# A change to a kernel

A Trainium2 kernel in raw Bass. Each change is traced through the code before it is run; then its result is given, and at the end why.

## The inputs

From the reference program:

~~~python
kernel_name = 'mk_flamingo_gated_d2_seqx_r2_4098f0'
~~~

The reference program's inputs, by name, type and shape:

~~~text
x: float32 [8, 100, 512]
ctx_1024: float32 [8, 722, 512]
mask_Bx1xSxS2_ik0: int32 [8, 1, 100, 722]
g_xattn: float32 [2]
g_ffn: float32 [2]
L0_xattn_w_q: float32 [512, 512]
L0_xattn_b_q: float32 [512]
L0_xattn_w_k: float32 [512, 512]
L0_xattn_b_k: float32 [512]
L0_xattn_w_v: float32 [512, 512]
L0_xattn_b_v: float32 [512]
L0_xattn_w_out: float32 [512, 512]
L0_xattn_b_out: float32 [512]
L0_ffn_gate_w: float32 [512, 64]
L0_ffn_shared_gate_w: float32 [512, 1]
L0_ffn_shared_gate_up_w: float32 [512, 2048]
L0_ffn_shared_down_w: float32 [1024, 512]
L0_ffn_expert_gate_up_w: float32 [64, 512, 512]
L0_ffn_expert_down_w: float32 [64, 256, 512]
L1_xattn_Wq: float32 [512, 512]
L1_xattn_bq: float32 [512]
L1_xattn_Wk: float32 [512, 512]
L1_xattn_bk: float32 [512]
L1_xattn_Wv: float32 [512, 512]
L1_xattn_bv: float32 [512]
L1_xattn_Wo: float32 [512, 512]
L1_xattn_bo: float32 [512]
L1_ffn_gate_w: float32 [512, 8]
L1_ffn_gate_b: float32 [8]
L1_ffn_sh_w1: float32 [512, 2048]
L1_ffn_sh_b1: float32 [2048]
L1_ffn_sh_w2: float32 [2048, 512]
L1_ffn_sh_b2: float32 [512]
L1_ffn_ew1: float32 [8, 512, 2048]
L1_ffn_eb1: float32 [8, 2048]
L1_ffn_ew2: float32 [8, 2048, 512]
L1_ffn_eb2: float32 [8, 512]
~~~

## The kernel

This version passes the check below. Parts that the changes do not touch are left out, as marked.

~~~python
import numpy as np
import concourse.bass as bass
from concourse import mybir
from contextlib import ExitStack
F32 = mybir.dt.float32
F32R = mybir.dt.float32r
I32 = mybir.dt.int32
U32 = mybir.dt.uint32
ALU = mybir.AluOpType
ACT = mybir.ActivationFunctionType
AX = mybir.AxisListType
P = 128
B, S, D = 8, 100, 512
SK = 722
H, DH = 16, 32
DC = D // P
HPC = P // DH
T = B * S
# ... lines 19 to 26 left out
E0, K0, CAP, I0, IS0 = 64, 8, 256, 256, 1024
E1, K1, I1 = 8, 2, 2048
TILES0 = (T * K0 + E0 * P) // P
# ... lines 30 to 36 left out
RING = 6
# ... lines 38 to 41 left out
PARTS = ((0, 0), (0, 1), (1, 0))
# ... lines 43 to 63 left out
def layer_norm(nc, env, loads, inputs=None):
    with ExitStack() as cx:
        def sb(n, s):
            return cx.enter_context(nc.sbuf_tensor(env.name(n), s, F32))
        def sem(n):
            return env.semaphore(n)
# ... lines 70 to 81 left out
        with nc.Block() as block:
# ... lines 83 to 128 left out
            def _(sp):
                if inputs:
                    x_rows, g_attention, g_ffn = inputs
                    sp.dma_start(env.gate[:, 0:2], g_attention.broadcast_to([P, 2])).then_inc(gate_in, 16)
                    sp.dma_start(env.gate[:, 2:4], g_ffn.broadcast_to([P, 2])).then_inc(gate_in, 16)
# ... lines 134 to 137 left out
def attention(nc, env, layer, masked, w_q, b_q, w_k, b_k, w_v, b_v, w_o, b_o):
    with ExitStack() as cx:
        def sb(n, s, dt=F32):
            return cx.enter_context(nc.sbuf_tensor(env.name(n), s, dt))
        def sem(n):
            return env.semaphore(n)
# ... lines 144 to 150 left out
        NS = len(SPLIT)
        high_ready, low_ready = sem("high_ready"), sem("low_ready")
        with ExitStack() as cq:
# ... lines 154 to 172 left out
            with nc.Block() as block:
                @block.sync
                def _(sp):
                    if ahead:
                        sp.dma_start(bq[:, :], b_q).then_inc(wq_in, 16)
                    sp.dma_start(bo[:, :], b_o.broadcast_to([S, D])).then_inc(bo_in, 16)
# ... lines 179 to 210 left out
                def _(dve):
                    dve.wait_ge(wq_in, 16 if ahead else 32)
                    for n in range(2 * DC):
# ... lines 214 to 221 left out
                        if not ahead and 4 <= n < 4 + NS:
                            k0, k1 = SPLIT[n - 4]
                            dve.wait_ge(high_ready, n - 3)
                            dve.tensor_tensor(ctx[1][:, :, k0:k1], first_raw[:, :, k0:k1],
                                              ctx[0][:, :, k0:k1].bitcast(F32), ALU.subtract).then_inc(low_ready, 1)
                if not ahead:
                    @block.scalar
                    def _(act):
                        for n, (raw_w, w) in enumerate(((wk_raw, wk), (wv_raw, wv))):
                            act.wait_ge(kv_in[n], 16)
                            act.activation(w[0][:, :, :], raw_w[:, :, :], ACT.Copy).then_inc(high_done, 1)
# ... lines 233 to 240 left out
        qb = [[sb(f"qb{p}{part}", [P, DC, S], F32R) for part in ("_high", "_low")] for p in range(2)]
# ... lines 242 to 357 left out
        def split_high(act, part):
            k0, k1 = SPLIT[part]
            act.activation(ctx[0][:, :, k0:k1], raw[:, :, k0:k1], ACT.Copy).then_inc(high_ready, 1)
        def split_low(dve, b, part):
            k0, k1 = SPLIT[part]
            dve.wait_ge(high_ready, b * NS + part + 1)
            dve.tensor_tensor(ctx[1][:, :, k0:k1], raw[:, :, k0:k1], ctx[0][:, :, k0:k1].bitcast(F32), ALU.subtract)\
                .then_inc(low_ready, 1)
# ... lines 366 to 368 left out
        with nc.Block() as block:
            @block.sync
            def _(sp):
                if masked:
                    sp.dma_start(madd[0][:, :].bitcast(I32), env.mask[0]).then_inc(mask_in[0], 16)
                sp.dma_start(raw, env.ctxT[1]).then_inc(ctx_in, 16)
                if masked:
                    sp.dma_start(madd[1][:, :].bitcast(I32), env.mask[1]).then_inc(mask_in[1], 16)
# ... lines 377 to 389 left out
                for t in range(B):
                    sp.wait_ge(xn_done, t + 1)
                    sp.dma_start(env.xn_rows[t * S:(t + 1) * S, :], xn[:, t, :]).then_inc(env.rows_out, 16)
            @block.gpsimd
            def _(pool):
# ... lines 395 to 397 left out
                def prepare(b, p, turn):
# ... lines 399 to 411 left out
                    pool.tensor_tensor(low, src, high.bitcast(F32), ALU.subtract).then_inc(q_ready, 1)
# ... lines 413 to 543 left out
            def _(dve):
# ... lines 545 to 562 left out
                def segments_apart(b, g):
# ... lines 564 to 567 left out
                    dve.tensor_tensor(apart[:, g, :, :], least[:, g, :].unsqueeze(1).broadcast_to([S, 2, HPC]),
                                      less_max[:, g, :, :], ALU.subtract).then_inc(apart_done, 1)
# ... lines 570 to 589 left out
                def layer_norm_of(t0, t1):
                    part = 1 if t0 else 0
# ... lines 592 to 597 left out
                    dve.wait_ge(var_done, t1 + part)
                    dve.tensor_scalar(stats[:, t0:t1, 0], mv[:, t0:t1, 1], EPS, None, ALU.add).then_inc(var_done, 1)
                    dve.wait_ge(std_done, part + 1)
                    dve.reciprocal(rstd[:, t0:t1], std[:, t0:t1]).then_inc(rstd_done, 1)
                    dve.wait_ge(rstd_done, part + 1)
                    for t in range(t0, t1):
                        dve.tensor_scalar(xn[:, t, :], x[:, t, :], mv[:, t, 0:1], rstd[:, t:t + 1],
                                          ALU.subtract, ALU.mult).then_inc(xn_done, 1)
# ... lines 606 to 699 left out
            def _(act):
                def turned(b, g, j):
                    act.wait_ge(pv_mm, b * NG + g + 1)
                    for half in range(2):
                        act.wait_ge(t_mm, 2 * (b * H + g * HPC + j) + half + 1)
                        act.activation(pTs[:, g % 2, j, 3 * half:3 * half + 3, :].rearrange("k c q -> k (c q)"),
                                       pt[:, half, 0:3 * S], ACT.Copy).then_inc(t_out, 1)
# ... lines 707 to 722 left out
                def next_high(b, part):
                    act.wait_ge(ctx_in, b * 16)
                    act.wait_ge(piece_mm, b * NPIECE + (PIECES.index(LAST_READER[part]) + 1 - NPIECE))
# ... lines 726 to 793 left out
                def roots(t0, t1, part):
                    act.wait_ge(var_done, t1 + part + 1)
                    act.activation(std[:, t0:t1], stats[:, t0:t1, 0], ACT.Sqrt).then_inc(std_done, 1)
                roots(0, B - 1, 0)
                for t in range(B):
# ... lines 799 to 801 left out
                    act.activation(xnT[:, :, t * S:(t + 1) * S],
                                   ps[t % HPC][:, 0:DC * S].rearrange("p (c q) -> p c q", c=DC), ACT.Copy).then_inc(xn_copied, 1)
def dense_and_route(nc, env, layer, E, K, gate_b, b_up, w_down, b_down):
    swiglu = layer == 0
# ... lines 806 to 808 left out
    with ExitStack() as cx:
        def sb(n, s, dt=F32):
            return cx.enter_context(nc.sbuf_tensor(env.name(n), s, dt))
        def sem(n):
            return env.semaphore(n)
        def pb(n, s):
            return cx.enter_context(nc.psum_tensor(env.name(n), s, F32))
        xnT, acc, wg, wu = env.xnT, env.acc_tiles, env.wg, env.wu
        UPW = 2 * IS0 if swiglu else I1
        def before_it(*shapes, dt=F32R):
            with ExitStack() as later:
                return [later.enter_context(nc.sbuf_tensor(env.name("after"), s, dt)) for s in shapes]
# ... lines 821 to 839 left out
        ones, before = sb("ones", [P, P]), sb("before", [P, P])
# ... lines 841 to 843 left out
        NS = slots // P
# ... lines 845 to 862 left out
                second, *env.xg_first = [later.enter_context(nc.sbuf_tensor(env.name("after"), s, dt)) for s, dt in (
                    ([P, K, 3, NS], F32R), ([P, D], F32), ([P, D], F32))]
# ... lines 865 to 872 left out
        if not swiglu:
            table = unused[0:NS, :, :]
        slot_at = sb("slot_at", [P, G, K], I32 if swiglu else U32)
        gate_in, up_in, small_in = env.gate_in, env.up_in, sem("small_in")
        NM = 2 if swiglu else 1
# ... lines 878 to 880 left out
        xs, ws = env.xs, [env.ws[0:2], [env.ws[2], sb("ws1_low", [P, DC, NM, P], F32R)]]
        x_high, x_low, w_high, w_low = sem("x_high"), sem("x_low"), sem("w_high"), sem("w_low")
# ... lines 883 to 887 left out
        NT = TILES0 if swiglu else TILES1 + AHEAD1
# ... lines 889 to 899 left out
        texp, tcount = sb("texp", [1, NT]), sb("tcount", [1, 1])
# ... lines 901 to 918 left out
        env.x_in = [sem(f"x_in{p}") for p in range(2 if swiglu else 1)]
        shapes_ready, rows_back, env.sum_begun = sem("shapes_ready"), sem("rows_back"), sem("sum_begun")
# ... lines 921 to 930 left out
        with nc.Block() as block:
            @block.sync
            def _(sp):
                if not swiglu:
                    sp.dma_start(b1[:, :], b_up).then_inc(small_in, 16)
                    sp.dma_start(gb[:, :], gate_b.broadcast_to([P, E])).then_inc(small_in, 16)
                    sp.dma_start(rowb[:, :], b_down.broadcast_to([P, D])).then_inc(small_in, 16)
# ... lines 938 to 944 left out
                if not swiglu:
                    sp.wait_ge(env.rows_out, 16 * B)
# ... lines 947 to 950 left out
                if NDH > 1:
                    sp.wait_ge(w_low, FC)
# ... lines 953 to 970 left out
                if swiglu:
                    sp.wait_ge(up_mm, NP_)
                    for n in range(RING):
                        sp.dma_start(env.ring[:, n, :, :], env.w_expert[n]).then_inc(env.ring_in[n], 16)
                for t in range(G):
                    begin_sum(t)
                sp.wait_ge(env.rows_out, 16 * B)
            @block.gpsimd
            def _(pool):
# ... lines 980 to 1012 left out
                pool.iota(tile_i[:, :], pattern=[[1, NT]], base=0, channel_multiplier=0).then_inc(const_done, 1)
                def split_low(f):
                    pool.wait_ge(w_high, f + 1)
                    pool.sem_inc(passed, 1)
                    pool.tensor_tensor(ws[f % 2][1][:, :, :, :], wu_by_chunk[:, :, :, f * P:(f + 1) * P],
                                       ws[f % 2][0][:, :, :, :].bitcast(F32), ALU.subtract).then_inc(w_low, 1)
                    pool.wait_ge(w_low, f + 1)
                    pool.sem_inc(passed, 1)
# ... lines 1021 to 1054 left out
                if swiglu:
# ... lines 1056 to 1063 left out
                    pool.wait_ge(env.rows_out, 16 * B)
# ... lines 1065 to 1079 left out
                if not swiglu:
                    pool.wait_ge(env.rows_out, 16 * B)
# ... lines 1082 to 1086 left out
            def _(pe):
# ... lines 1088 to 1098 left out
                for n in range(NP_):
# ... lines 1100 to 1117 left out
                    if f < LOWS_BY_POOL:
                        pe.wait_ge(w_low, f + 1)
# ... lines 1120 to 1168 left out
            def _(act):
                act.wait_ge(up_in, 16)
                def split_high(f):
                    if f >= 2:
                        act.wait_ge(up_mm, 2 * f - 2)
                    act.activation(ws[f % 2][0][:, :, :, :], wu_by_chunk[:, :, :, f * P:(f + 1) * P], ACT.Copy)\
                        .then_inc(w_high, 1)
                split_high(0)
                for half in range(2):
                    at = slice(half * TH, (half + 1) * TH)
                    act.activation(xs[0][:, :, at], xnT[:, :, at], ACT.Copy).then_inc(x_high, 1)
                    act.wait_ge(logit_rows, half + 1)
                    act.activation(logitT[:, at], pg[half][0:EX, 0:TH], ACT.Copy).then_inc(logit_rows_out, 1)
# ... lines 1182 to 1186 left out
                def high_of_hidden(n):
                    f, at = n // 2, slice(n % 2 * TH, (n % 2 + 1) * TH)
                    act.wait_ge(up_out, n + 1)
                    act.activation(hidden_high(f)[:, at], hT[:, f, at], ACT.Copy).then_inc(down_high, 1)
# ... lines 1191 to 1196 left out
                for n in range(NP_):
                    f, half = n // 2, n % 2
                    act.wait_ge(up_mm, n + 1)
                    if swiglu:
# ... lines 1201 to 1205 left out
                        act.activation(up[n % 2][:, :], pu[n % 2][:, 0:TH], ACT.Copy).then_inc(up_out, 1)
                    else:
# ... lines 1208 to 1214 left out
                        if n == NP_ - 4:
                            act.wait_ge(w_low, FC)
# ... lines 1217 to 1229 left out
                if swiglu:
                    act.wait_ge(sig_ready, 1)
                    act.wait_ge(env.rows_out, 16 * B)
# ... lines 1233 to 1245 left out
            def _(dve):
                steps = [0]
                def link(ins):
                    steps[0] += 1
                    ins.then_inc(route_step, 1)
                    dve.wait_ge(route_step, steps[0])
                def over_experts(a):
                    return a.unsqueeze(2).broadcast_to([P, G, E])
                for half in range(2):
                    at = slice(half * TH, (half + 1) * TH)
                    dve.wait_ge(x_high, half + 1)
# ... lines 1257 to 1289 left out
                part, n, at = eq[:, :, :, :].rearrange("s t k e -> s t (k e)"), K, 0
                while n > 1:
# ... lines 1292 to 1295 left out
                    part, at = half_sum, at + G * n * E
# ... lines 1297 to 1333 left out
                if swiglu:
# ... lines 1335 to 1341 left out
                    dve.tensor_tensor(weight_low[:, :, :], weight[:, :, :], weight_high[:, :, :].bitcast(F32),
                                      ALU.subtract).then_inc(slots_ready, 1)
# ... lines 1344 to 1347 left out
                if swiglu:
                    for n in range(BY_POOL, NP_):
                        f, half = n // 2, n % 2
                        if half == 0 and f + 1 < FC:
                            late = f + 1
                            dve.wait_ge(w_high, late + 1)
# ... lines 1354 to 1360 left out
                else:
# ... lines 1362 to 1365 left out
                    def low_of_hidden(n, count):
                        f, at = n // 2, slice(n % 2 * TH, (n % 2 + 1) * TH)
                        dve.wait_ge(down_high, count)
                        dve.tensor_tensor(hidden_low[:, f, at], hT[:, f, at], hidden_high(f)[:, at].bitcast(F32), ALU.subtract)\
                            .then_inc(down_low, 1)
                    def low_of_weights(hf, m, count):
                        dve.wait_ge(down_high, count)
                        for f in (2 * m, 2 * m + 1):
                            last = dve.tensor_tensor(down_low_of[hf][:, f, :], wd[hf][:, f, :],
                                                     down_high_of(hf, f).bitcast(F32), ALU.subtract)
# ... lines 1376 to 1380 left out
                    made = NLOW // 2
                def look_up(r):
                    link(dve.tensor_tensor(by_tile[:, :, :],
                                           tile_n[:, r:r + NR].unsqueeze(2).broadcast_to([1, NR, E]),
                                           ends[0:1, :].unsqueeze(1).broadcast_to([1, NR, E]), ALU.is_ge))
                    link(dve.tensor_reduce(texp[:, r:r + NR], by_tile[:, :, :], AX.X, ALU.add))
                def tile_tables():
# ... lines 1388 to 1393 stand in the diff
                        link(dve.tensor_tensor(by_turn, texp[:, :].unsqueeze(2).broadcast_to([1, NT, turns]),
                                               ring_n[:, :].unsqueeze(1).broadcast_to([1, NT, turns]), ALU.is_ge))
                        link(dve.tensor_reduce(turn_of[:, :], by_turn, AX.X, ALU.add))
# ... lines 1397 to 1402 stand in the diff
                    link(dve.tensor_reduce(tcount[:, :], texp[:, 0:NT // step], AX.X, ALU.add))
                    link(dve.tensor_copy(env.tile_count[:, 0:1], tcount[:, :]))
                    link(dve.tensor_scalar(tcount[:, :], tcount[:, :], -1.0, None, ALU.add))
                    link(dve.tensor_copy(env.tile_count[:, 1:2], tcount[:, :]))
                    link(dve.tensor_copy(env.tile_ends[:, 0:E], ends[0:1, :]))
                def slot_ones(t):
                    if t >= 2:
                        dve.wait_ge(slot_mm, t - 1)
                    dve.tensor_tensor(at_row[t % 2][:, :, :], row_n[:, :].unsqueeze(1).broadcast_to([P, K, P]),
                                      slot_row[:, t, :].unsqueeze(2).broadcast_to([P, K, P]), ALU.is_equal)\
                        .then_inc(row_done, 1)
                    dve.tensor_tensor(at_tile[t % 2][:, :, 1, :], column_n[:, :].unsqueeze(1).broadcast_to([P, K, NS]),
                                      slot_tile[:, t, :].unsqueeze(2).broadcast_to([P, K, NS]), ALU.is_equal)\
# ... lines 1416 to 1423 left out
                for n in range(NDH * G):
# ... lines 1425 to 1452 left out
                    if n == NT // NR:
# ... lines 1454 to 1463 left out
def experts_swiglu(nc, env, w_expert):
    with ExitStack() as cx:
        def sb(n, s, dt=F32):
            return cx.enter_context(nc.sbuf_tensor(env.name(n), s, dt))
        def sem(n):
            return env.semaphore(n)
        def pb(n, s):
            return cx.enter_context(nc.psum_tensor(env.name(n), s, F32))
        ident = env.ident
        FI = I0 // P
        ring = env.ring
# ... lines 1475 to 1485 stand in the diff
        ring_in, w_ready = env.ring_in, sem("w_ready")
        x_in = env.x_in
        added, sum_at_ready = [sem(f"added{p}") for p in range(2)], sem("sum_at_ready")
        index_ready, passed = sem("index_ready"), sem("passed")
        x_mm, x_ready, gu_mm, silu_done, h_ready = sem("x_mm"), sem("x_ready"), sem("gu_mm"), sem("silu_done"), sem("h_ready")
        h_mm, hT_ready, d_mm, y_ready = sem("h_mm"), sem("hT_ready"), sem("d_mm"), sem("y_ready")
        x_clear = sem("x_clear")
        raw_in, rest_in = [sem(f"raw_in{n}") for n in range(3)], sem("rest_in")
        ctx_high, w_high, ahead_low = sem("ctx_high"), sem("w_high"), sem("ahead_low")
        env.early_banks = [pb(f"pk{n}", [P, 512]) for n in range(EARLY)]
        def last_pair_of(engine):
# ... lines 1497 to 1502 stand in the diff
                def load(e, n):
                    sp.dma_start(ring[:, n, :, :], w_expert[bass.ds(e, 1), :, :, :].rearrange("a p c n -> (a p) c n"))\
                        .then_inc(ring_in[n], 16)
                def arrived(n, turn):
                    sp.wait_ge(ring_in[n], turn * 16 + 16)
                    sp.sem_inc(w_ready, 1)
                def replace(turn, n):
                    ahead = n + 2
                    arrived(ahead % RING, turn - 1 + ahead // RING)
                    e = turn * RING + (n - RING)
                    at = slice(e, e + 1) if isinstance(e, int) else bass.ds(e, 1)
                    ended = sp.value_load(env.tile_ends[0:1, at], min_val=1, max_val=TILES0)
                    sp.wait_ge(d_mm, ended)
                    load(turn * RING + n, n)
                for n in range(2):
                    arrived(n, 0)
                turns, rest = E0 // RING, E0 % RING
                with sp.Fori(1, turns) as turn:
                    for n in range(RING):
                        replace(turn, n)
                for n in range(rest):
                    replace(turns, n)
                for e in range(E0 - RING + 2, E0):
                    arrived(e % RING, e // RING)
# ... lines 1527 to 1532 stand in the diff
            @block.gpsimd
            def _(pool):
                n_pairs = pairs_of(pool)
                for p in range(2):
                    pool.memset(xg[p][:, :], 0.0).then_inc(x_clear, 1)
                pool.wait_ge(x_clear, 2)
                def fetch(t, p):
                    at = slice(t, t + 1) if isinstance(t, int) else bass.ds(t, 1)
# ... lines 1541 to 1543 left out
                    pool.indirect_dma_start(
                        out=xg[p][:, :], out_offset=None, in_=env.xn_rows[:, :],
                        in_offset=bass.IndirectOffsetOnAxis(ap=index_now[p][:, 0:1], axis=0),
                        bounds_check=T - 1, oob_is_err=False).then_inc(x_in[p], 16)
                def fetch_next(i, p):
                    pool.wait_ge(x_mm, i * 2 + (p - 1))
# ... lines 1550 to 1578 left out
                with pool.Fori(3, n_pairs + 1) as i:
# ... lines 1580 to 1585 left out
                for p in range(2):
                    pool.wait_ge(added[p], n_pairs * 16)
                    pool.sem_inc(passed, 1)
                    pool.wait_ge(x_in[p], n_pairs * 16 + 16)
                    pool.sem_inc(passed, 1)
            @block.tensor
            def _(pe):
                n_pairs = pairs_of(pe)
                def rows_turned(p, arrived, rows=xg):
                    pe.wait_ge(x_in[p], arrived)
# ... lines 1596 to 1616 stand in the diff
                    for f in range(FI):
# ... lines 1618 to 1624 stand in the diff
                        last = pe.matmul(pd[p][:, :], hT[p][:, f, :], wdn[f], start=f == 0, stop=f == FI - 1)
                    last.then_inc(d_mm, 1)
                def tile(t, i, p, first):
                    gate_up(t, p, lambda: None if first else hidden_turned(t - 1, 1 - p))
                    rows_turned(1 - p, (i + p) * 16 + 16, env.xg_first if first else xg)
                    if not first:
                        down(t - 1, 1 - p)
# ... lines 1632 to 1634 left out
                with pe.Fori(1, n_pairs) as i:
                    tile(i * 2, i, 0, False)
                    tile(i * 2 + 1, i, 1, False)
                hidden_turned(n_pairs * 2 - 1, 1)
                down(n_pairs * 2 - 1, 1)
# ... lines 1640 to 1643 left out
            def _(act):
                n_pairs = pairs_of(act)
                act.sem_inc(y_ready, 2)
                def row_out(t, i, p, first=False):
                    act.wait_ge(d_mm, t + 1)
                    if not first:
                        act.wait_ge(added[p], i * 16)
                    at = slice(t, t + 1) if isinstance(t, int) else bass.ds(t, 1)
                    act.activation(y[p][:, :], pd[p][:, :], ACT.Copy, scale=env.slot_weight[:, at]).then_inc(y_ready, 1)
# ... lines 1653 to 1669 stand in the diff
                    act.activation(env.mid_first[0][:, :, k0:k1], env.raw_ahead[2][:, :, k0:k1], ACT.Copy)\
# ... lines 1671 to 1685 stand in the diff
                def hidden_out(t, p):
                    dve.wait_ge(h_mm, t + 1)
                    dve.tensor_copy(hT[p][:, :, :], ph[:, 0:FI, :]).then_inc(hT_ready, 1)
# ... lines 1689 to 1697 stand in the diff
                    tile(i * 2, 0, False)
                    tile(i * 2 + 1, 1, False)
                hidden_out(n_pairs * 2 - 1, 1)
                for n, (k0, k1) in enumerate(SPLIT):
                    dve.wait_ge(ctx_high, n + 1)
                    dve.tensor_tensor(env.mid_first[1][:, :, k0:k1], env.raw_ahead[2][:, :, k0:k1],
                                      env.mid_first[0][:, :, k0:k1].bitcast(F32), ALU.subtract).then_inc(ahead_low, 1)
                for n in range(2):
                    dve.wait_ge(w_high, n + 1)
                    dve.tensor_tensor(env.wide_first[2 * n + 1][:, :, :], env.raw_ahead[n][:, :, :],
                                      env.wide_first[2 * n][:, :, :].bitcast(F32), ALU.subtract).then_inc(ahead_low, 1)
def experts_gelu(nc, env, w_chunks, b_up, b_down):
    with ExitStack() as cx:
        def sb(n, s, dt=F32):
            return cx.enter_context(nc.sbuf_tensor(env.name(n), s, dt))
        def sem(n):
            return env.semaphore(n)
        def pb(n, s):
            return cx.enter_context(nc.psum_tensor(env.name(n), s, F32))
        ident = env.ident
        NQ = I1 // 512
# ... lines 1719 to 1724 left out
        xT = [sb(f"xT{part}", [P, DC, P], F32R) for part in ("_high", "_low")]
        WS, WS_DOWN = (0, 1, 2, 1), {1: 0, 2: 2}
        ws = [[sb(f"ws{n}{part}", [P, 4, 512], F32R) for part in ("_high", "_low")] for n in range(3)]
        x_high = sem("x_high")
        w_high, w_low = [sem(f"w_high{q}") for q in range(NQ)], [sem(f"w_low{q}") for q in range(NQ)]
# ... lines 1730 to 1732 left out
        hs = [sb(f"hs{part}", [P, 2, FQ, P], F32R) for part in ("_high", "_low")]
# ... lines 1734 to 1736 left out
        px = pb("px", [P, DC, P])
# ... lines 1738 to 1744 left out
        x_mm, x_ready, biased, h_ready = sem("x_mm"), sem("x_ready"), sem("biased"), sem("h_ready")
# ... lines 1746 to 1754 left out
        with nc.Block() as block:
# ... lines 1756 to 1778 left out
            def _(pool):
                n_tiles = tiles_of(pool)
                def fetch(t):
# ... lines 1782 to 1785 left out
                    pool.indirect_dma_start(
                        out=xg[:, :], out_offset=None, in_=env.xn_rows[:, :],
                        in_offset=bass.IndirectOffsetOnAxis(ap=index_now[:, 0:1], axis=0)).then_inc(x_in, 16)
# ... lines 1789 to 1802 left out
                def fetch_next(t):
                    pool.wait_ge(x_mm, t)
# ... lines 1805 to 1819 left out
            def _(pe):
                n_tiles = tiles_of(pe)
                pe.sem_inc(down_mm, NQ)
                def rows_turned(t):
# ... lines 1824 to 1826 left out
                    last.then_inc(x_mm, 1)
                rows_turned(0)
                with pe.Fori(0, n_tiles) as t:
                    e = expert_of(pe, t)
                    def up(q):
                        pe.wait_ge(w_low[q], t + 2)
# ... lines 1833 to 1863 left out
                    pe.wait_ge(x_ready, t + 1)
# ... lines 1865 to 1878 left out
            def _(act):
                n_tiles = tiles_of(act)
                def split_high(t, q, e):
                    act.wait_ge(w_in[q], e * 16 + 16)
                    act.activation(ws[WS[q]][0][:, :, :], w[q][:, :, :], ACT.Copy).then_inc(w_high[q], 1)
                def split_down_high(t, q, e):
                    act.wait_ge(w_in[NQ + q], e * 16 + 16)
                    act.activation(ws[WS_DOWN[q]][0][:, :, :], w[NQ + q][:, :, :], ACT.Copy).then_inc(d_high[q], 1)
                def x_high_out(t):
                    act.wait_ge(x_mm, t + 1)
                    act.activation(xT[0][:, :, :], px[:, :, :], ACT.Copy).then_inc(x_high, 1)
# ... lines 1890 to 1893 left out
                with act.Fori(0, n_tiles) as t:
# ... lines 1895 to 1904 left out
                    def hidden_out(q):
                        act.wait_ge(h_mm, t * NQ + q + 1)
                        dst, ready = (hs[0], hs_high) if q in WS_DOWN else (hT, hT_ready)
                        act.activation(dst[:, q // 2], ph[q % 2][:, :, :], ACT.Copy).then_inc(ready, 1)
# ... lines 1909 to 1930 left out
            def _(dve):
# ... lines 1932 to 1934 left out
                for q in range(NQ):
                    dve.sem_inc(w_low[q], 1)
                for q in WS_DOWN:
                    dve.sem_inc(d_low[q], 1)
                def split_low(t, q):
                    dve.wait_ge(w_high[q], t + 1)
                    dve.tensor_tensor(ws[WS[q]][1][:, :, :], w[q][:, :, :], ws[WS[q]][0][:, :, :].bitcast(F32),
                                      ALU.subtract).then_inc(w_low[q], 1)
                def split_down_low(t, q):
                    parts = ws[WS_DOWN[q]]
                    dve.wait_ge(d_high[q], t + 1)
                    dve.tensor_tensor(parts[1][:, :, :], w[NQ + q][:, :, :], parts[0][:, :, :].bitcast(F32),
                                      ALU.subtract).then_inc(d_low[q], 1)
                def x_low_out(t):
                    dve.wait_ge(x_high, t + 1)
                    dve.tensor_tensor(xT[1][:, :, :], px[:, :, :], xT[0][:, :, :].bitcast(F32), ALU.subtract)\
                        .then_inc(x_ready, 1)
# ... lines 1952 to 1991 left out
def combine_and_normalise(nc, env):
    with ExitStack() as cx:
        def sb(n, s, dt=F32):
            return cx.enter_context(nc.sbuf_tensor(env.name(n), s, dt))
        def sem(n):
            return env.semaphore(n)
# ... lines 1998 to 2016 left out
        with nc.Block() as block:
            @block.sync
            def _(sp):
                for t in range(B):
                    for part, sums in zip(moe, env.moe_sum):
                        sp.dma_start(part[:, t, :], sums[t * S:(t + 1) * S, :]).then_inc(sums_in[t], 16)
# ... lines 2023 to 2037 left out
            def _(act):
# ... lines 2039 to 2041 left out
                for i, what in enumerate(MADE_AHEAD):
# ... lines 2043 to 2050 left out
                    else:
                        act.activation(v0[:, what[1], :], bank_of(what)[:, :], ACT.Copy).then_inc(v_out, 1)
                for t in range(B):
                    act.wait_ge(turned, t + 1)
                    act.activation(xnT[:, :, t * S:(t + 1) * S], pT[t % 2][:, :, :], ACT.Copy).then_inc(copied, 1)
            @block.vector
            def _(dve):
                def keys_low(n):
                    g, (k0, k1) = K_AHEAD[n][1], SEG[K_AHEAD[n][2]]
                    dve.wait_ge(k_high, n + 1)
                    dve.scalar_tensor_tensor(out=kT[1][:, g, k0:k1], in0=bank_of(K_AHEAD[n])[:, 0:k1 - k0],
                                             scalar=bk[:, g:g + 1], in1=kT[0][:, g, k0:k1].bitcast(F32),
                                             op0=ALU.add, op1=ALU.subtract).then_inc(k_out, 1)
# ... lines 2064 to 2077 left out
                for t in range(B):
                    dve.tensor_scalar(xn[:, t, :], x[:, t, :], mv[:, t, 0:1], rstd[:, t:t + 1],
                                      ALU.subtract, ALU.mult).then_inc(xn_done, 1)
                keys_low(6)
                keys_low(7)
def program(nc, a, out):
    env = Env()
# ... lines 2085 to 2088 left out
    env.name = name
    held = []
    def semaphore(n):
        held.append(nc.alloc_semaphore(name(n)))
        return held[-1]
    env.semaphore = semaphore
# ... lines 2095 to 2098 left out
    env.ctxT, env.mask = a["ctxT"], a["mask"]
    env.xn_rows = nc.dram_tensor("xn_rows", [TOKEN_ROWS, D], F32).ap()
    env.moe_sums = [nc.dram_tensor(f"moe_sum{n}", [MOE_ROWS, D], F32).ap() for n in range(2)]
    env.x_rows = nc.dram_tensor("x_rows", [T, D], F32).ap()
    slot_table = nc.dram_tensor("slot_table", [SLOTS1 + G * P * K1, 2], F32).ap()
    with ExitStack() as cx:
        def sb(n, s, dt=F32):
            return cx.enter_context(nc.sbuf_tensor(n, s, dt))
        with nc.sbuf_tensor("hidden_high", [P, 8, T], F32R) as hidden_high, nc.sbuf_tensor("last_high", [P, 1, D], F32R) as last_high:
            env.hidden_high, env.last_high = hidden_high, last_high
        with nc.sbuf_tensor("x_tiles", [P, G, D], F32) as x_tiles:
            env.x_tiles = x_tiles
        env.x = sb("x", [S, B, D])
        with nc.sbuf_tensor("after_xnT", [P, K0, 3, SLOTS0 // P], F32R) as after_xnT:
            env.after_xnT = [after_xnT]
        env.xnT, env.ident = sb("xnT", [P, DC, T]), sb("ident", [P, P])
        env.gate = sb("gate", [P, 4])
        env.inputs = (a["x"], a["g_xattn"], a["g_ffn"])
        def first(side, *shapes):
            with ExitStack() as cx:
                return [cx.enter_context(nc.sbuf_tensor(name("first"), s, dt, side=side)) for s, dt in shapes]
        env.mid_first = first("left", *[([P, DC, SK], F32R)] * 2)
        weights = [([P, DC, D], F32R)] * 4
        attends = first("right", *weights, ([P, DC, D], F32), ([P, DC, T], F32), ([P, KC, D], F32),
                        ([P, DC, S], F32), *[([S, SK], F32)] * 2)
        env.wide_first, env.wide_later = attends[0:4], attends[4:]
        kept = first("left", ([P, 2 * DC * SK], F32), *[([P, DC], F32)] * 3, ([P, KC, D], F32),
                     ([P, 2, HPC, KC, S], F32), *[([P, DC, SK], F32R)] * 2, *[([P, DC, D], F32)] * 2, ([P, DC, SK], F32))
        env.kT, env.raw_ahead = kept[6:8], kept[8:11]
        env.wq_ahead, env.bk_ahead = first("left", ([P, 2 * DC * SK + 5232], F32), ([P, DC, D], F32), ([P, DC], F32))[1:]
        env.kv_ahead = [a[f"l1_{n}"] for n in ("wk", "wv", "bk", "wq")]
        def attend(layer):
            pre = f"l{layer}_"
            attention(nc, env, layer, layer == 0, *(a[pre + n] for n in ("wq", "bq", "wk", "bk", "wv", "bv", "wo", "bo")))
# ... lines 2133 to 2141 stand in the diff
            env.slot_token, env.slot_weight = table("slot_token", [P, SLOTS0 // P], U32), table("slot_weight", [P, SLOTS0 // P])
        def layer_of(layer, dense_args, experts):
            EX = E0 + 1 if layer == 0 else E1
            NM = 2 if layer == 0 else 1
            env.wu, *rest = first("right", ([P, DC, 2048], F32), *[([P, DC, T], F32R)] * 2, *[([P, DC, NM, P], F32R)] * 3,
                                 ([P, G, EX - 1 if layer == 0 else EX], F32R))
            env.xs, env.ws, env.chosen_r = rest[0:2], rest[2:5], rest[5]
# ... lines 2149 to 2151 left out
            with nc.sbuf_tensor(f"mid{layer}", [P, 2 * DC * SK], F32) as mid, ExitStack() as held_here:
                env.mid = mid
                env.xn, env.acc_tiles = (mid[rows, 0:n * D].rearrange("s (t n) -> s t n", n=D)
                                         for rows, n in ((slice(0, S), B), (slice(0, P), G)))
# ... lines 2156 to 2165 left out
                env.gate_in, env.up_in, env.rows_out = semaphore("gate_in"), semaphore("up_in"), semaphore("rows_out")
                pre = f"l{layer}_"
                env.gate_w, env.w_up = a[pre + "gate"], a[pre + "up"]
                with ExitStack() as until_experts:
                    right = held_here if layer == 0 else until_experts
                    env.ring = right.enter_context(nc.sbuf_tensor(f"ring{layer}", [P, RING, DC + I0 // P, D], F32, side="right"))
                    if layer == 0:
                        env.ring_in = [semaphore(f"ring_in{n}") for n in range(RING)]
# ... lines 2174 to 2180 left out
        env.moe_sum, env.w_expert = env.moe_sums[0:2], a["l0_ew"]
        layer_of(0, (E0, K0, None, None, a["l0_down"], None), lambda: experts_swiglu(nc, env, a["l0_ew"]))
        env.slot_table, env.moe_sum = slot_table, [out.rearrange("b s n -> (b s) n")]
        layer_of(1, (E1, K1, a["l1_gate_b"], a["l1_up_b"], a["l1_down"], a["l1_down_b"]),
                 lambda: experts_gelu(nc, env, a["l1_ew"], a["l1_eb1"], a["l1_eb2"]))
def lay_out(i):
# ... lines 2187 to 2193 left out
    def row(b):
# ... lines 2195 to 2228 left out
~~~

## The check

Each version is built for the chip and then run in the instruction-level simulator with its race detector on. The run must end, and the outputs must be finite and agree with the reference within bounds. A version can fail by a data race, a semaphore race, a deadlock, NaN or inf, wrong values, a read of memory that it has not written, or a refusal by the build. The simulator fills memory that was never written with NaN and refuses most reads of bytes that still belong to an earlier tile.

## Change 1, to the kernel above

~~~diff
--- before.py
+++ after.py
@@ -1388,6 +1388,8 @@
                     link(dve.tensor_scalar(texp[:, :], texp[:, :], float(E - 1), None, ALU.min))
                     link(dve.tensor_copy(env.tile_expert[:, 0:NT], texp[:, :]))
                     if swiglu:
+                        link(dve.tensor_copy(env.tile_expert[:, NT:NT + 2], texp[:, NT - 1:NT].broadcast_to([1, 2])))
+                    if swiglu:
                         turns = E // RING
                         by_turn = by_tile[:, :, :].rearrange("a r e -> a (r e)")[:, 0:NT * turns]                            .rearrange("a (t n) -> a t n", n=turns)
                         link(dve.tensor_copy(ring_n[:, :], ring_i[:, :]))
@@ -1397,6 +1399,7 @@
                         link(dve.scalar_tensor_tensor(out=texp[:, :], in0=turn_of[:, :], scalar=-float(RING),
                                                       in1=texp[:, :], op0=ALU.mult, op1=ALU.add))
                         link(dve.tensor_copy(env.tile_buffer[:, 0:NT], texp[:, :]))
+                        link(dve.tensor_copy(env.tile_buffer[:, NT:NT + 2], texp[:, NT - 1:NT].broadcast_to([1, 2])))
                     step = 2 if swiglu else 1
                     evens = tile_n[:, :].rearrange("a (n s) -> a n s", s=step)[:, :, 0]
                     link(dve.tensor_scalar(texp[:, 0:NT // step], evens, ends[0:1, E - 1:E], None, ALU.is_lt))
@@ -1475,11 +1478,13 @@
         index_now = [sb(f"index_now{p}", [P, 1], U32) for p in range(2)]
         sum_at = [sb(f"sum_at{p}", [P, 1], U32) for p in range(2)]
         xg = [sb(f"xg{p}", [P, D]) for p in range(2)]
-        xT = [sb(f"xT{p}", [P, DC, P]) for p in range(2)]
+        xT = [sb(f"xT{part}", [P, DC, P], F32R) for part in ("_high", "_low")]
         sg = [sb(f"sg{p}", [P, I0]) for p in range(2)]
         h = [sb(f"h{p}", [P, I0]) for p in range(2)]
         hT = [sb(f"hT{p}", [P, FI, P]) for p in range(2)]
         y = [sb(f"y{p}", [P, D]) for p in range(2)]
+        ws = [[sb(f"ws{p}{part}", [P, DC, 2 * I0], F32R) for part in ("_high", "_low")] for p in range(2)]
+        x_high, w_high, w_low = sem("x_high"), sem("w_high"), sem("w_low")
         px, ph = pb("px", [P, DC, P]), pb("ph", [P, 4, P])
         pgu = [pb(f"pgu{p}", [P, 2 * I0]) for p in range(2)]
         pd = [pb(f"pd{p}", [P, D]) for p in range(2)]
@@ -1497,6 +1502,10 @@
             return engine.value_load(env.tile_count[0:1, 1:2], min_val=MIN_PAIRS0 - 1, max_val=TILES0 // 2 - 1)
         def pairs_of(engine):
             return engine.value_load(env.tile_count[0:1, 0:1], min_val=MIN_PAIRS0, max_val=TILES0 // 2)
+        def gate_up_weights(engine, t):
+            at = slice(t, t + 1) if isinstance(t, int) else bass.ds(t, 1)
+            place = engine.value_load(env.tile_buffer[0:1, at], min_val=0, max_val=RING - 1)
+            return ring[:, bass.ds(place, 1), 0:DC, :].rearrange("p a c n -> p (a c) n")
         with nc.Block() as block:
             @block.sync
             def _(sp):
@@ -1527,6 +1536,10 @@
                 for n, (there, src) in enumerate(((env.raw_ahead[2], env.ctxT[0]), (env.raw_ahead[0], env.kv_ahead[0]),
                                                   (env.raw_ahead[1], env.kv_ahead[1]))):
                     sp.dma_start(there[:, :, :], src).then_inc(raw_in[n], 16)
+                n_pairs = pairs_of(sp)
+                sp.wait_ge(gu_mm, n_pairs * 2)
+                sp.wait_ge(w_high, n_pairs * 2 + 2)
+                sp.wait_ge(w_low, n_pairs * 2 + 1)
                 sp.dma_start(env.bk_ahead[:, :], env.kv_ahead[2]).then_inc(rest_in, 16)
                 sp.dma_start(env.wq_ahead[:, :, :], env.kv_ahead[3]).then_inc(rest_in, 16)
                 sp.wait_ge(rest_in, 32)
@@ -1596,21 +1609,20 @@
                     for c in range(DC):
                         last = pe.transpose(px[:, c, :], rows[p][:, c * P:(c + 1) * P], ident[:, :])
                     last.then_inc(x_mm, 1)
-                def weights(t, row):
+                def down_weights(t):
                     at = slice(t, t + 1) if isinstance(t, int) else bass.ds(t, 1)
                     place = pe.value_load(env.tile_buffer[0:1, at], min_val=0, max_val=RING - 1)
-                    return [ring[:, bass.ds(place, 1), row + n, :].rearrange("p a n -> p (a n)")
-                            for n in range(DC if row == 0 else FI)]
+                    return [ring[:, bass.ds(place, 1), DC + n, :].rearrange("p a n -> p (a n)") for n in range(FI)]
                 def gate_up(t, p, between):
-                    at = slice(t, t + 1) if isinstance(t, int) else bass.ds(t, 1)
-                    e = pe.value_load(env.tile_expert[0:1, at], min_val=0, max_val=E0 - 1)
-                    wgu = weights(t, 0)
-                    pe.wait_ge(w_ready, e + 1)
+                    pe.wait_ge(w_low, t + 1)
                     pe.wait_ge(x_ready, t + 1)
                     for c in range(DC):
                         if c == DC // 2:
                             between()
-                        last = pe.matmul(pgu[p][:, :], xT[p][:, c, :], wgu[c], start=c == 0, stop=c == DC - 1)
+                        for i, j in PARTS:
+                            last = pe.matmul(pgu[p][:, :], xT[i][:, c, :], ws[p][j][:, c, :],
+                                             start=c == 0 and (i, j) == PARTS[0],
+                                             stop=c == DC - 1 and (i, j) == PARTS[-1])
                     last.then_inc(gu_mm, 1)
                 def hidden_turned(t, p):
                     pe.wait_ge(h_ready, t + 1)
@@ -1618,7 +1630,7 @@
                         last = pe.transpose(ph[:, f, :], h[p][:, f * P:(f + 1) * P], ident[:, :])
                     last.then_inc(h_mm, 1)
                 def down(t, p):
-                    wdn = weights(t, DC)
+                    wdn = down_weights(t)
                     pe.wait_ge(y_ready, t + 1)
                     pe.wait_ge(hT_ready, t + 1)
                     for f in range(FI):
@@ -1653,17 +1665,33 @@
                 def silu(t, p):
                     act.wait_ge(gu_mm, t + 1)
                     act.activation(sg[p][:, :], pgu[p][:, 0:I0], ACT.Silu).then_inc(silu_done, 1)
-                silu(0, 0)
-                silu(1, 1)
+                def x_high_out(t):
+                    act.wait_ge(x_mm, t + 1)
+                    act.activation(xT[0][:, :, :], px[:, :, :], ACT.Copy).then_inc(x_high, 1)
+                def split_high(t, p):
+                    at = slice(t, t + 1) if isinstance(t, int) else bass.ds(t, 1)
+                    e = act.value_load(env.tile_expert[0:1, at], min_val=0, max_val=E0 - 1)
+                    wgu = gate_up_weights(act, t)
+                    act.wait_ge(w_ready, e + 1)
+                    act.activation(ws[p][0][:, :, :], wgu, ACT.Copy).then_inc(w_high, 1)
+                def units(t, p):
+                    silu(t, p)
+                    x_high_out(t + 1)
+                    split_high(t + 2, p)
+                x_high_out(0)
+                split_high(0, 0)
+                split_high(1, 1)
+                units(0, 0)
+                units(1, 1)
                 row_out(0, 0, 0, True)
-                silu(2, 0)
+                units(2, 0)
                 row_out(1, 0, 1, True)
-                silu(3, 1)
+                units(3, 1)
                 row_out(2, 1, 0)
                 with act.Fori(2, n_pairs) as i:
-                    silu(i * 2, 0)
+                    units(i * 2, 0)
                     row_out(i * 2 - 1, i - 1, 1)
-                    silu(i * 2 + 1, 1)
+                    units(i * 2 + 1, 1)
                     row_out(i * 2, i, 0)
                 act.wait_ge(raw_in[0], 16)
                 for k0, k1 in SPLIT:
@@ -1671,15 +1699,22 @@
                         .then_inc(ctx_high, 1)
                 last_pair = last_pair_of(act)
                 row_out(last_pair * 2 + 1, last_pair, 1)
+                act.wait_ge(w_low, n_pairs * 2 + 1)
                 for n in range(2):
                     act.wait_ge(raw_in[n + 1], 16)
                     act.activation(env.wide_first[2 * n][:, :, :], env.raw_ahead[n][:, :, :], ACT.Copy).then_inc(w_high, 1)
             @block.vector
             def _(dve):
                 n_pairs = pairs_of(dve)
-                def rows_out(t, p):
-                    dve.wait_ge(x_mm, t + 1)
-                    dve.tensor_copy(xT[p][:, :, :], px[:, :, :]).then_inc(x_ready, 1)
+                def rows_out(t):
+                    dve.wait_ge(x_high, t + 1)
+                    dve.tensor_tensor(xT[1][:, :, :], px[:, :, :], xT[0][:, :, :].bitcast(F32), ALU.subtract)\
+                        .then_inc(x_ready, 1)
+                def split_low(t, p):
+                    wgu = gate_up_weights(dve, t)
+                    dve.wait_ge(w_high, t + 1)
+                    dve.tensor_tensor(ws[p][1][:, :, :], wgu, ws[p][0][:, :, :].bitcast(F32), ALU.subtract)\
+                        .then_inc(w_low, 1)
                 def hidden(t, p):
                     dve.wait_ge(silu_done, t + 1)
                     dve.tensor_tensor(h[p][:, :], sg[p][:, :], pgu[p][:, I0:], ALU.mult).then_inc(h_ready, 1)
@@ -1689,9 +1724,11 @@
                 def tile(t, p, first):
                     if not first:
                         hidden_out(t - 1, 1 - p)
-                    rows_out(t + 1, 1 - p)
+                    split_low(t + 1, 1 - p)
+                    rows_out(t + 1)
                     hidden(t, p)
-                rows_out(0, 0)
+                rows_out(0)
+                split_low(0, 0)
                 tile(0, 0, True)
                 tile(1, 1, False)
                 with dve.Fori(1, n_pairs) as i:
@@ -2133,9 +2170,9 @@
         def routing_tables(layer, held_here):
             def table(n, s, dt=F32):
                 return held_here.enter_context(nc.sbuf_tensor(f"{n}{layer}", s, dt))
-            env.tile_expert, env.tile_count = table("tile_expert", [1, TILES0], I32), table("tile_count", [1, 2], I32)
+            env.tile_expert, env.tile_count = table("tile_expert", [1, TILES0 + 2], I32), table("tile_count", [1, 2], I32)
             env.tile_ends = table("tile_ends", [1, E0], I32)
-            env.tile_buffer = table("tile_buffer", [1, TILES0], I32)
+            env.tile_buffer = table("tile_buffer", [1, TILES0 + 2], I32)
             env.index_first = [table(f"index_first{p}_", [P, 1], U32) for p in range(2 if layer == 0 else 1)]
             if layer == 1:
                 env.xg_first = [table("xg_first", [P, D])]
~~~

### Trace

1. The hunks, in order.
- Tables: `tile_expert` and `tile_buffer` gain entries NT and NT+1, copied from `texp[:, NT-1:NT]`.
- Buffers: `xT` becomes an F32R high/low pair. `ws` adds four [128, 4, 512] F32R tensors. `x_high, w_high, w_low` are new semaphores.
- `gate_up_weights` is a dynamic view of `ring`.
- sync: three waits before the `bk_ahead` and `wq_ahead` loads.
- PE: `gate_up` makes three products per chunk from `xT` and `ws` and waits on `w_low`. The expert load and the `w_ready` wait go.
- Act: `x_high_out`, `split_high`, `units`, and a `w_low` wait before the `wide_first` copies.
- DVE: `rows_out` makes the low half and `split_low` is new.
- Allocation: both tables widen to TILES0+2.

2. Tables. TILES0 = (6400+8192)/128 = 114, so the widened tables hold 116 entries. The largest `t+2` is 2·57+1 = 115, which is in bounds. The value at NT-1 is already written to `texp`, and `link` orders each copy. The second copy follows the `texp` update to ring place. Entries are written before they are read.

3. Does `ws` collide with buffers loaded ahead? `x` 16384 + `xnT` 12800 + `ident` 512 + `gate` 16 = 29712. `mid` adds 23104, giving 52816. With 32-byte rounding the tables take about 2272, giving 55088. The four index tensors give 55216, `xg` 59312, `xT` 63408, and `sg`, `h`, `hT` 69552. `y` ends at 73648 and `ws` (32768) ends at 106416. `wq_ahead` starts at 29712+44032 = 73744, so it lies inside `ws`. `raw_ahead` starts at 29712+23104+48+12288+19200+23104 = 107456, just above `ws`. The unguarded `raw_ahead` loads are therefore clear by about 1 KiB. The guarded loads wait for `gu_mm` 2np, `w_high` 2np+2 and `w_low` 2np+1, the exact totals of the splits. With the 73728-byte ring on the right, the printed total is about 180 KB, below 208 KiB.

4. First trips. Act runs `x_high_out(0)`, `split_high(0,0)` and `split_high(1,1)`, so `w_high`=2. DVE `rows_out(0)` waits `x_high`≥1. `split_low(0,0)` waits `w_high`≥1 and makes `w_low`=1. PE `gate_up(0)` waits `w_low`≥1 and `x_ready`≥1. DVE `tile(0)` does `split_low(1,1)` on `w_high`≥2. Then `units(0,0)` waits `gu_mm`≥1, `x_mm`≥2 and fills `ws[0][0]` for tile 2. Nothing blocks.

5. Is single-buffered `xT` overwritten early? `x_high_out(t+1)` follows `silu(t)`, which waits `gu_mm`≥t+1, so `gate_up(t)` has finished with it. The low half follows `x_high`. PE rewrites `px` only after waiting `x_ready` for the previous tile. `ws[p][0]` for t+2 also comes after `gu_mm` t+1. `ws[1-p][1]` for t+1 waits `w_high`≥t+2, which act raises only after `gu_mm`≥t. All closed.

6. Deadlock through the ring? `split_high(t+2)` waits `w_ready`≥e+1. Expert e arrives after sync has loaded e+3, so it needs `d_mm`≥ends(e-3). If every expert has one tile, that is `d_mm`≥t, meaning `down(t-1)`. It needs `y_ready`≥t, which is the initial 2 plus `row_out(t-3)`, already issued. It also needs `hidden_out(t-1)`, which does not depend on `split_high(t+2)`. No cycle for this case. Empty experts depend on the data and are not shown.

7. Ring reads against replacement: sync reloads a place after `d_mm` passes the expert's last tile. That implies `gate_up`, hence `w_low`, hence both splits of those tiles. Padding tiles use expert 63 in place 3, which is not reloaded.

8. The name `w_high`. The hunk assigns `x_high, w_high, w_low = ...`, but the retained line `ctx_high, w_high, ahead_low = sem("ctx_high"), sem("w_high"), sem("ahead_low")` rebinds it below. All closures then use that second semaphore. Splits and the `wide_first` copies share it. Act's counts are 1..2np+2 for the splits, then 2np+3 and 2np+4 for `wide_first[0]` and `wide_first[2]`.

9. Who waits for those last two? The DVE tail is untouched: `for n in range(2): dve.wait_ge(w_high, n + 1)`, followed by a `tensor_tensor` reading `raw_ahead[n]` and `wide_first[2 * n]`. Thresholds 1 and 2 were met before the first tile finished. With np=50, act's first wide copy brings the count to 103, while DVE waits for 1. That wait formerly also carried act's `raw_in[n + 1]` wait.

10. Could another wait close it? DVE first waits `ctx_high`≥n+1 for the SPLIT pieces. Act raises those before `row_out(last_pair * 2 + 1, ...)`, which waits for the last `d_mm`, and before `act.wait_ge(w_low, n_pairs * 2 + 1)`, `raw_in[1]` and the copy. So `ctx_high` says nothing about `wide_first[0]`. The last `hidden_out` waits only `h_mm`, before the last `down`. The architecture page of the Trainium skill says engines run in parallel and are ordered only through semaphores, so act's write and DVE's read are unordered. DVE's read of `raw_ahead[n]` is likewise unordered against its load.

11. A second overlap: `wide_first` is the top 32768 bytes on the right, ring offsets 40960 to 73728 if the ring is also topmost. DVE's `wide_first[3]` then covers 40960–49152, including place 3's down rows at 45056–49152. PE's last `down` may still read them when its tile uses expert 63. The old wait held DVE until after the last `row_out`.

12. PE rules: F32R operands have matching shapes, with N = 512 in one bank. `start` is set only for c=0 with the first part and `stop` only at the end. `px` is read by act, then by DVE after `x_high`. No fault there.

13. Weighing. The main loop appears sound. The tail's stale thresholds leave DVE's read of `wide_first` unordered with act's write on every schedule. Wrong values or stale reads would be consequences, but the race detector should meet the unordered access first. The forecast is a data race.

Verdict before the run: it fails with a data race (chance of passing: 4 in 100).

### Result

The version failed with a data race.

~~~text
RaceCondition: Single-core race (core 0)
READ(first_21) without proper synchronization with prior op WRITE(first_21) that updates raw_in1_324 to 16, but this READ only waited on raw_in1_324 >= 0. The prior op is SDMA packets on HWDGE queue of SP (qSPDynamicHW) engines 0,1,2,3,4,5,6,7,8,9,10,11,12,13,14,15 (#126 on engine 0).
Prior Instruction I-9682 :  SP DMACopy out=[dt.float32@first_21_set:[[2048, 128], [1, 2048]]] in=[dt.float32@in_l1_wk_set:[[2048, 128], [1, 2048]]] queue=qSPDynamicHW mode=Copy oob_is_err=True cce_op=AluOpType.bypass single_packet=False ant_dge_precooked=True  update:S[raw_in1_324]+=16
Current Instruction I-10709 : DVE TensorTensor wait:S[w_high_328]>=1 out=[dt.float32r@first_4_set:[[2048, 128], [1, 2048]]] in=[dt.float32@first_21_set:[[2048, 128], [1, 2048]], dt.float32@first_3_set:[[2048, 128], [1, 2048]]] op=AluOpType.subtract  update:S[ahead_low_329]++1
~~~

## Trying a fix

Step 9 found this fault: `first_21` is `raw_ahead[0]`, `raw_in1_324` is `raw_in[1]`, and `w_high_328` >= 1 is the DVE tail's stale wait. Since the splits raise `w_high` 2·`n_pairs`+2 times, the two wide copies need thresholds 2·`n_pairs`+3 and +4.

~~~diff
--- before.py
+++ after.py
@@ -1741,5 +1741,5 @@
                                       env.mid_first[0][:, :, k0:k1].bitcast(F32), ALU.subtract).then_inc(ahead_low, 1)
                 for n in range(2):
-                    dve.wait_ge(w_high, n + 1)
+                    dve.wait_ge(w_high, n_pairs * 2 + n + 3)
                     dve.tensor_tensor(env.wide_first[2 * n + 1][:, :, :], env.raw_ahead[n][:, :, :],
                                       env.wide_first[2 * n][:, :, :].bitcast(F32), ALU.subtract).then_inc(ahead_low, 1)
~~~

The new thresholds are reached only by the wide copies, which follow `raw_in[1]`, `raw_in[2]`, the last `row_out` and the last `w_low`. That orders the raw loads, the high halves and the ring's last readers before the DVE tail. No wait of act depends on that tail, so no cycle appears. The remaining risk is a second fault in buffers or in the ring's early prefetch, for which the recount finds no evidence. Chance of passing: 85 in 100.

The patched version passed the check.

The pass agrees with the recount: by the code, thresholds 2·`n_pairs`+3 and +4 answer to the two wide copies alone. The patch cures the fault and gives up nothing, since it restores the order that the DVE tail had before the change. It leaves one semaphore counting two kinds of work, and the first `w_high` allocated but unused; a name of its own for the splits would mend the declaration. The patched version was not run on a chip.

## Why change 1 failed

A wait for at least a count stands for an event only while no earlier increment can reach that count. The rule comes from the code and from the Trainium skill's architecture page: engines synchronise only through semaphores. Before the change only the two `wide_first` copies raised this semaphore, so 1 and 2 meant those copies. A chip would be harmed too (not run): the DVE could subtract before the load, or before act's copy into `wide_first[0]`, giving wrong low weight halves.

The trace in hindsight. The forecast of a data race was right, and steps 8, 9 and 10 hold. Step 13 led with the `wide_first` pair, whereas the message names the pair at the end of step 10, the `raw_ahead` load against the DVE read; the cause is the same. Recounted: 114 tiles, 2·n_pairs + 2 splits, 2·n_pairs + 1 low splits, 103 for 50 pairs, `ws` ending at 106416.

Step 3 uses left-out `KC` as 6, and step 11 supposes that the ring is topmost. Step 3 also rounds the tables to 32 bytes but not `gate` (16) or the three [P, DC] tensors; rounding those too moves its addresses by 16 to 64 bytes and changes no conclusion.

In the patched version the DVE tail follows the last `row_out` again, which closes the overlap of step 11. Step 6 left empty experts open; the patched version keeps that loop, and its pass covers only the test's routing.

To carry over. When a change adds a semaphore under a Python name, search the whole function for a later binding of that name. Then recount every untouched wait on it against all its increments, including what those waits carried along, here a DMA's completion.
